# A change to a kernel

A Trainium2 kernel in raw Bass. Each change is traced through the code before it is run; then its result is given, and at the end why.

## The inputs

From the reference program:

~~~python
kernel_name = 'mk_decoder_postln_d2_seqx_r8_f597c8'
~~~

The reference program's inputs, by name, type and shape:

~~~text
x: float32 [32, 128, 128]
ctx_1024: float32 [32, 128, 128]
L0_attn_Wq: float32 [128, 2048]
L0_attn_Wk: float32 [128, 2048]
L0_attn_Wv: float32 [128, 2048]
L0_attn_Wo: float32 [2048, 128]
L0_attn_omega: float32 [16, 32]
L0_attn_mu_raw: float32 [16]
L0_attn_sigma_raw: float32 [16]
L0_attn_eta_raw: float32 [16]
L0_attn_gamma_raw: float32 [16]
L0_attn_tau: float32 [16]
L0_attn_nu_raw: float32 [16]
L0_xattn_igate_w: float32 [8, 384]
L0_xattn_igate_b: float32 [8]
L0_xattn_fgate_w: float32 [8, 384]
L0_xattn_fgate_b: float32 [8]
L0_xattn_ln_scale: float32 [128]
L0_ffn_gate_w: float32 [128, 8]
L0_ffn_gate_b: float32 [8]
L0_ffn_sh_w1: float32 [128, 512]
L0_ffn_sh_b1: float32 [512]
L0_ffn_sh_w2: float32 [512, 128]
L0_ffn_sh_b2: float32 [128]
L0_ffn_ew1: float32 [8, 128, 512]
L0_ffn_eb1: float32 [8, 512]
L0_ffn_ew2: float32 [8, 512, 128]
L0_ffn_eb2: float32 [8, 128]
L1_attn_Wqt: float32 [128, 32]
L1_attn_Wkt: float32 [128, 32]
L1_attn_Wqs: float32 [128, 96]
L1_attn_Wks: float32 [128, 96]
L1_attn_Wv: float32 [128, 128]
L1_attn_Wout: float32 [128, 128]
L1_attn_bout: float32 [128]
L1_attn_w_sigma: float32 [1]
L1_xattn_W: float32 [128, 256]
L1_xattn_b: float32 [128]
L1_ffn_gate_w: float32 [8, 128]
L1_ffn_lb_bias: float32 [8]
L1_ffn_expert_gate_w: float32 [8, 64, 128]
L1_ffn_expert_up_w: float32 [8, 64, 128]
L1_ffn_expert_down_w: float32 [8, 128, 64]
L1_ffn_shared_gate_w: float32 [128, 128]
L1_ffn_shared_up_w: float32 [128, 128]
L1_ffn_shared_down_w: float32 [128, 128]
~~~

## The kernel

This version passes the check below. Parts that the changes do not touch are left out, as marked.

~~~python
import math
from contextlib import ExitStack
import concourse.bass as bass
from concourse import mybir
B, N, D = 32, 128, 128
GB = 4
G = B // GB
W = GB * N
H0, DH0 = 16, 64
H1, DH1 = 8, 16
E0, I0 = 8, 512
CH = I0 // 128
# ... lines 13 to 17 left out
RING = 5
H2, DH2 = 16, 8
# ... lines 20 to 24 left out
NEG = -1.0e30
# ... lines 26 to 28 left out
def decoder(nc, a, out, x5_scratch, x5T_scratch, x_sorted, y_sorted):
# ... lines 30 to 34 left out
    with ExitStack() as ctx:
# ... lines 36 to 39 left out
        bank = [ctx.enter_context(nc.psum_tensor(f"bank{i}", [128, W], fp32)) for i in range(8)]
        def rows(ap, d=D):
            return ap[:, 0:GB * d].rearrange("p (b d) -> p b d", b=GB)
        work = sb("work", 128, 24 * W)
# ... lines 44 to 46 left out
        res = {name: sb("sb_" + name, *a[name].shape) for name in a
               if name not in streamed + phase2 + ("dist", "tramp", "wvT0", "wo0", "sel24")}
        res["dist"], res["tramp"] = wk[0][:, 0:N], wk[0][:, N:2 * N]
        res["sel24"] = work[0:72, 2 * W:4 * W].rearrange("p (h n) -> p h n", h=H1)
        sel24, m_parts = sb("sel24", 72, H1, 128, dtype=bf16), sb("m_parts", 72, W, dtype=bf16)
        res["wvT0"], res["wo0"] = (work[:, i * W:(i + 4) * W].rearrange("p (h d) -> p h d", h=H0) for i in (4, 8))
        for_tables = ("par", "cols", "tramp", "freq", "dist", "mask_ij")
        rest = [name for name in res if name not in for_tables]
        ident, dist, mask_ij, mask_ji, tramp, cols = (res[k] for k in
                                                      ("ident", "dist", "mask_ij", "mask_ji", "tramp", "cols"))
        sgn, top_rows, low_rows, ones_col = (cols[:, i:i + 1] for i in range(4))
        half_cols = cols[:, 40:72]
        head_mask1 = cols[:, 8:16]
        slot_mask = cols[:, 16:16 + SLOTS]
        rank = cols[:, 32:40]
        block_no = cols[0:1, 72:72 + BLOCKS]
        before, ones_sq = res["before"], res["ones_sq"]
        table_space = sb("table_space", 128, 6 * H0 * N)
        cosT, sinT, dec, dec_inv, wgt, bias_t = (
            table_space[:, i * H0 * N:(i + 1) * H0 * N].rearrange("p (h n) -> p h n", h=H0) for i in range(6))
        x5T_all, x5_all = (table_space[:, i * G * W:(i + 1) * G * W].rearrange("p (g n) -> p g n", g=G)
                           for i in range(2))
        late, at = {}, 2 * G * W
        for name in phase2:
            shape = a[name].shape
            size = shape[1] * shape[2]
            late[name] = table_space[0:shape[0], at:at + size].rearrange("p (k n) -> p k n", k=shape[1])
            at += size
        vo = sb("vo", 128, H0, D)
        par = res["par"]
        p_abs = wk[1][:, 0:4 * H0]
# ... lines 78 to 83 stand in the diff
        v1 = sb("v1", 128, GB, H1, DH1 + 1)
        act_row = [sb(f"act_row{i}", 128, GB, D) for i in range(2)]
        act_T, seq_T = sb("act_T", 128, W), sb("seq_T", 128, W)
        row_x = sb("row_x", 128, GB, D)
        resid_x, resid_a = rows(wk[13]), rows(wk[22])
        hid = [sb(f"hid{c}", 128, W)[:] for c in range(CH)]
        moe_bias, acc = sb("moe_bias", 128, GB, D), sb("acc", 128, GB, D)
        tok = sb("tok", 128, GB, D)
        w_ring = [sb(f"w_ring{i}", 128, 2 * I0 + CH) for i in range(RING)]
        x_quad, y_quad = ([sb(f"{n}_quad{i}", 128, GB, D) for i in range(2)] for n in ("x", "y"))
        xT_quad = [wk[4], wk[5]]
        y_back = [hid[2], hid[3]]
        head_ctx = [wk[2], wk[3]] + [x[:].rearrange("p b d -> p (b d)") for x in x_quad]
        class Norm:
            def __init__(self, name, like=None):
# ... lines 99 to 108 left out
        norm_rows = sb("norm_rows", 128, 2, N)
# ... lines 110 to 126 left out
        m2_parts = [m_parts, sb("m2_parts", 72, W, dtype=bf16)]
# ... lines 128 to 133 left out
        logit1, sel1 = sb("logit1", 128, G, GB, E1), sb("sel1", 128, G + 1, GB, E1)
# ... lines 135 to 138 left out
        loaded, loaded_first, tables, par_a, par_v = (sem(n) for n in (
            "loaded", "loaded_first", "tables", "par_a", "par_v"))
        in_x, in_ctx = sem("in_x"), sem("in_ctx")
        chain_v, chain_a = sem("chain_v"), sem("chain_a")
        q_proj, k_proj, v_proj = sem("q_proj"), sem("k_proj"), sem("v_proj")
# ... lines 144 to 149 left out
        fold, fold_sb, sums_inv, head_out = (sem(n) for n in ("fold", "fold_sb", "sums_inv", "head_out"))
# ... lines 151 to 188 left out
        def _(sp):
            for name in for_tables:
                sp.dma_start(res[name][:], a[name]).then_inc(loaded_first, 16)
            for name in rest:
                sp.dma_start(res[name][:], a[name]).then_inc(loaded, 16)
# ... lines 194 to 200 left out
            def quad_rows(scratch, q):
                return scratch[GB * q * N:(GB * q + quad_blocks(q)) * N].rearrange("(i p) d -> p i d", p=N)
# ... lines 203 to 235 left out
            sp.wait_ge(tables, 1)
            load_context(0)
            for q in range(LOAD):
                sp.dma_start(quad_rows(x_sorted, q), tok[:, 0:quad_blocks(q)]).then_inc(cleared, 16)
# ... lines 240 to 268 left out
        def _(dve):
            v = nc.vector
            count = [0]
            def link(ins):
                count[0] += 1
                ins.then_inc(chain_v, 1)
                dve.wait_ge(chain_v, count[0])
            def restart():
                dve.sem_clear(chain_v)
                count[0] = 0
            restart()
            dve.wait_ge(loaded_first, 16 * len(for_tables))
            v.scalar_tensor_tensor(p_abs[:], par[:, 0:64], -1.0, par[:, 0:64], ALU.mult, ALU.min).then_inc(par_v, 1)
            dve.wait_ge(par_a, 1)
            link(v.scalar_tensor_tensor(p_sp[:], par[:, 0:64], 0.0, p_abs[:], ALU.max, ALU.add))
            dve.wait_ge(par_a, 2)
            link(v.tensor_scalar(p_sig[:], p_sig[:], 1.0, None, ALU.add))
            link(v.reciprocal(p_sig[:], p_sig[:]))
# ... lines 287 to 293 stand in the diff
            link(v.scalar_tensor_tensor(amp, sig, 0.5, rmu, ALU.mult, ALU.mult))
            v.tensor_scalar(neg_amp, amp, -1.0, None, ALU.mult)
            link(v.tensor_tensor(base, eta, gam, ALU.add))
# ... lines 297 to 353 stand in the diff
                link(last)
                for b in range(GB):
                    last = v.bn_aggr(n.mv[:, b, :], n.st[:, b, :])
                last.then_inc(n.stats, 1)
            def norm_apply(n, g, i, src, dst, per=LNS, ahead=0):
                dve.wait_ge(n.ready, tally(g, ahead, per, i + 1))
                for b in range(GB):
                    last = v.tensor_scalar(dst[:, b], src[:, b], n.mv[:, b, 0:1], n.rstd[:, b:b + 1],
                                           ALU.subtract, ALU.mult)
                last.then_inc(n.out, 1)
            def norm(n, g, i, src, dst, per=LNS, ahead=0):
                norm_stats(n, src)
                norm_apply(n, g, i, src, dst, per, ahead)
            def inverse_root(n):
# ... lines 368 to 377 left out
            def bc(m):
                return m.unsqueeze(2).broadcast_to([128, m.shape[1], 8])
            def top2(p, oh1, oh2, m1, m2, t, r):
                rk = rank.unsqueeze(1).broadcast_to([128, m1.shape[1], 8])
# ... lines 382 to 390 left out
            bc_h = lambda t, h: t[:, h].unsqueeze(1).broadcast_to([128, GB, N])
            half = ((slice(0, DH0), slice(DH0, 128)), (slice(DH0, 128), slice(0, DH0)))
            def attn0_slot(s, g, d, rotated=None):
# ... lines 394 to 400 left out
                if s < H0:
                    for i, sm, dn in ((0, q_proj, q_parts), (2, k_proj, k_parts)):
# ... lines 403 to 408 left out
                        v.tensor_tensor(rows(wk[i]), rows(src), bc_h(cosT, s), ALU.mult)
                        for o, p in half:
                            last = v.tensor_tensor(rows(wk[i + 1][o]), rows(src[p]),
                                                   sinT[o, s].unsqueeze(1).broadcast_to([DH0, GB, N]), ALU.mult)
                        last.then_inc(dn, 1)
                h = s - 2
                if 0 <= h < H0:
# ... lines 416 to 418 left out
                    for b in range(GB):
                        last = v.scalar_tensor_tensor(M[:, b], dec_inv[:, h], nrm[:, h % 2, b:b + 1],
                                                      M[:, b], ALU.mult, ALU.add)
                    link(last)
                    v.scalar_tensor_tensor(M, M, 0.0, bc_h(wgt, h), ALU.min, ALU.mult).then_inc(maha, 1)
                h = s - 3
                if 0 <= h < H0:
# ... lines 426 to 428 left out
                    link(v.scalar_tensor_tensor(rows(wk[12]), rows(bank[4 + h % 2]), coef[:, h:h + 1],
                                                bc_h(bias_t, h), ALU.mult, ALU.add))
# ... lines 431 to 436 left out
            one_row = cols[0:8, 3:4].broadcast_to([8, N])
            def gates_forget(g, d):
                dve.wait_ge(in_ctx, tally(g, d, 32, 32))
                b_f = res["gate_b"][32:40, :]
                v.tensor_copy(v1[:, :, :, 0:DH1], wk[23][:].rearrange("p (b h d) -> p b h d", b=GB, h=H1))
# ... lines 442 to 444 left out
            def gates_scan(g, d):
                b_i = res["gate_b"][0:8, :]
                dve.wait_ge(gate_a, tally(g, d, 1, 1))
                link(v.scalar_tensor_tensor(logf[:], logf[:], 0.0, e_g[:], ALU.min, ALU.subtract))
                for b in range(GB):
                    c = slice(b * N, b * N + N)
# ... lines 451 to 454 left out
            def gates_max(g, d):
                dve.wait_ge(gate_rows, tally(g, d, 1, 1))
                for b in range(GB):
                    c = slice(b * N, b * N + N)
                    last = v.tensor_tensor_scan(m_g[:, c], one_row, a_g[:, c], -3.0e38, ALU.mult, ALU.max)
                link(last)
            def gates_parts(g, d):
                link(v.tensor_copy(m_parts[0:8, :], m_g[:]))
                link(v.tensor_tensor(logf[:], m_g[:], m_parts[0:8, :], ALU.subtract))
                link(v.tensor_copy(m_parts[32:40, :], logf[:]))
                v.tensor_tensor(m_parts[64:72, :], logf[:], m_parts[32:40, :], ALU.subtract).then_inc(gate_max, 1)
# ... lines 466 to 469 left out
            def scale_q2(g):
                dve.wait_ge(qkv2, g * 3 + 2)
                v.tensor_scalar(q2, bank[0][:], q_scale[:], None, ALU.mult).then_inc(q2_sb, 1)
            def xattn(g, d):
# ... lines 474 to 509 left out
                for i in range(2):
                    last = v.tensor_tensor(hr[:, 2 * i:2 * i + 2], nv[i][:, :, :, 0:DH1],
                                           rden[:, 2 * i:2 * i + 2].unsqueeze(3).broadcast_to([128, 2, H1, DH1]),
# ... lines 513 to 517 left out
                link(v.tensor_tensor(resid_x, resid_x, res["ln_scale"][:].unsqueeze(1).broadcast_to([128, GB, D]),
# ... lines 519 to 525 left out
                norm_apply(norm_x, g, 2, resid_x, tok, ahead=d)
# ... lines 527 to 530 left out
            def router_softmax(g, d):
                dve.wait_ge(rt_logit, tally(g, d, 1, 1))
                link(v.tensor_tensor(pr, bank[7][:, 0:32].rearrange("p (b e) -> p b e", b=GB),
                                     res["gate_b0"][:].unsqueeze(1).broadcast_to([128, GB, E0]), ALU.add))
# ... lines 535 to 552 left out
            def sort_tokens(g, d):
                dve.wait_ge(ranks, tally(g, d, 1, 1))
                rank_in, count = bank[5][:, 0:GB * E0].rearrange("p (b e) -> p b e", b=GB), bank[5][:, 32:40]
                link(v.tensor_scalar(nblk[:], count, 1.0 / N, 0.498, ALU.mult, ALU.add))
                link(v.tensor_scalar(nblk[:], nblk[:], MAGIC, None, ALU.add))
                link(v.tensor_scalar(nblk[:], nblk[:], -MAGIC, None, ALU.add))
                link(v.tensor_tensor_scan(blk_end[:], ones_col.broadcast_to([128, E0]), nblk[:], 0.0,
                                          ALU.mult, ALU.add))
                v.tensor_tensor(past[:], block_no.unsqueeze(2).broadcast_to([1, BLOCKS, E0]),
                                blk_end[0:1].unsqueeze(1).broadcast_to([1, BLOCKS, E0]), ALU.is_ge)
# ... lines 563 to 566 left out
                v.scalar_tensor_tensor(slot[:], blk_base[:].unsqueeze(1).broadcast_to([128, GB, E0]), float(N), rank_in,
# ... lines 568 to 578 left out
            def take_rows(q, g):
# ... lines 580 to 582 left out
                n = quad_blocks(q) * N
# ... lines 584 to 590 left out
            def combine(g):
                dve.wait_ge(gathered, g * (TOPK * GB * 16) + TOPK * GB * 16)
                dve.wait_ge(moe_acc, g + 1)
                for k in range(TOPK):
                    for b in range(GB):
                        last = v.scalar_tensor_tensor(acc[:, b], rows(y_back[k])[:, b], weight[:, k, b:b + 1],
                                                      acc[:, b], ALU.mult, ALU.add)
                    link(last)
            def heads_and_experts(g, d, heads, experts, tail):
                between = {}
                if tail:
                    between = {0: lambda: tail_out(g, d - 2), 2: lambda: centre_of(norm_t, g, 2, d - 2)}
                for s in range(H0 + 5):
                    if heads:
# ... lines 605 to 610 stand in the diff
                        tail_mix(g, d - 2)
                    if tail and s == 3:
                        tail_logits(g, d - 2)
                if experts:
                    take_rows(0, g)
                    add_shared(g)
                    take_block(0, g)
                    take_block(1, g)
                    take_rows(1, g)
                if heads:
                    attn0_sum(g, d)
                    dve.wait_ge(attn_out, tally(g, d, 1, 1))
                    norm_stats(norm_x, resid_a)
                if experts:
# ... lines 625 to 628 left out
                if experts:
# ... lines 630 to 632 left out
                if experts:
# ... lines 634 to 636 left out
                if experts:
# ... lines 638 to 642 left out
                if experts:
# ... lines 644 to 646 left out
                if experts:
# ... lines 648 to 650 left out
                if experts:
# ... lines 652 to 656 left out
                if experts:
# ... lines 658 to 663 left out
            def attn1(g, more):
                def split_max(i):
                    P = m2_parts[i]
# ... lines 667 to 683 left out
                v.tensor_scalar(cbc[:], csum[:].unsqueeze(2).broadcast_to([128, GB, N]), 1.0 / N, None,
# ... lines 685 to 701 left out
            def tail_logits(g, d):
                dve.wait_ge(rl_logit, tally(g, d, 1, 1))
                v.tensor_tensor(logit1[:, bass.ds(g + d, 1)].rearrange("p g b e -> p (g b) e"),
                                bank[7][:, 0:GB * E1].rearrange("p (b e) -> p b e", b=GB),
                                res["lb_bias"][:].unsqueeze(1).broadcast_to([128, GB, E1]),
# ... lines 707 to 744 left out
            link(v.tensor_tensor(sel1[:, 0:G].rearrange("p g b e -> p (g b) e"), oh1, oh2, ALU.add))
# ... lines 746 to 749 left out
            v.tensor_reduce(router_sum[:, 0], sel1[:, 0:G].rearrange("p g b e -> p e (g b)"), X, ALU.add)
# ... lines 751 to 799 left out
        def _(act):
            count = [0]
            def link(ins):
                count[0] += 1
                ins.then_inc(chain_a, 1)
                act.wait_ge(chain_a, count[0])
            def restart():
                act.sem_clear(chain_a)
                count[0] = 0
            def fn(o, i, f, **k):
                return nc.scalar.activation(o, i, f, **k)
            restart()
            act.preload_act_table_set("natural_log_exp_and_others")
            act.wait_ge(par_v, 1)
# ... lines 814 to 833 stand in the diff
                fn(n.rstd[:], n.ln[:], ACT.Exp, scale=-0.5).then_inc(n.ready, 1)
            def norm_tail(g, i, src_bank, dst, d=0):
                norm(norm_t, g, i, ahead=d)
                act.wait_ge(centred, tally(g, d, 2, i))
                for b in range(GB):
                    last = fn(dst[:, b], rows(src_bank)[:, b], ACT.Identity, bias=centre[:, b:b + 1],
                              scale=norm_t.rstd[:, b:b + 1])
                last.then_inc(norm_t.out, 1)
            def t_to_T(g, i, src_bank, d=0):
                act.wait_ge(t_tr, tally(g, d, LNS, i + 1))
                fn(seq_T[:], src_bank[:], ACT.Copy).then_inc(t_T_sb, 1)
            def attn0_slot(s, g, d):
                n = lambda k: tally(g, d, H0, k)
                def square(h):
                    act.wait_ge(qk_rot, tally(g, d, 2 * H0, 2 * h + 2))
                    fn(wk[8][:], wk[4 + h % 2][:], ACT.Square)
                    fn(wk[9][:], wk[6 + h % 2][:], ACT.Square).then_inc(squares, 1)
# ... lines 851 to 853 left out
                if 0 <= h < H0:
# ... lines 855 to 858 left out
                    for b in range(GB):
                        last = fn(P[:, b], rows(wk[12])[:, b], ACT.Exp, bias=negmax[:, h % 2, b:b + 1],
# ... lines 861 to 865 left out
                if 0 <= h < H0:
# ... lines 867 to 869 left out
                    fn(wk[16 + h % 3][:], bank[2][:], ACT.Copy).then_inc(v_sb, 1)
                h = s - 6
                if 0 <= h < H0:
# ... lines 873 to 875 left out
                    fn(wk[19 + h % 2][:], bank[prob_T_bank(h)][:], ACT.Copy).then_inc(prob_T_sb, 1)
                h = s - 1
                if 0 <= h < H0:
                    act.wait_ge(norm_sums, n(h + 1))
                    fn(norm_rows[:].rearrange("p t n -> p (t n)"), bank[3][:, 0:2 * N], ACT.Copy).then_inc(norm_sums_sb, 1)
                    act.wait_ge(norms, n(h + 1))
                    fn(nrm[:, h % 2, :].rearrange("p (r t) -> p t r", t=2),
                       bank[3][:, 2 * N:4 * N].rearrange("p (t r w) -> p t r w", t=2, r=4)[:, :, :, 0],
                       ACT.Copy).then_inc(norms_sb, 1)
                h = s - 2
                if 0 <= h < H0:
                    act.wait_ge(maha, n(h + 1))
                    fn(bank[4 + h % 2][:], bank[4 + h % 2][:], ACT.Ln, bias=1.0).then_inc(log_done, 1)
            def mask_k2(g):
                act.wait_ge(qkv2, g * 3 + 1)
                for n in range(SLOTS):
                    fn(k2[n], bank[1][:], ACT.Copy, scale=slot_mask[:, n:n + 1]).then_inc(k2_masked, 1)
            def attn0_T(g, d):
                act.wait_ge(stored, tally(g, d, 32, -16) if d else 16)
                act.wait_ge(x_tr, tally(g, d, 2, 1))
                fn(seq_T[:], bank[1][:], ACT.Copy).then_inc(x_T_sb, 1)
            def gates_forget(g, d):
                act.wait_ge(gate_v, tally(g, d, 1, 1))
                link(fn(gate[1][:], gate[0][:], ACT.Exp))
                fn(gate[1][:], gate[1][:], ACT.Ln, bias=res["cols"][0:8, 6:7]).then_inc(gate_a, 1)
            def gates_total(g, d):
                act.wait_ge(gate_T, tally(g, d, 1, 1))
                fn(eM[:].rearrange("p b h -> p (b h)"), bank[0][:, 0:GB * H1], ACT.Exp, scale=-1.0).then_inc(gate_eM, 1)
            def xattn(g, d):
                for h in range(H1):
                    act.wait_ge(arg_done, tally(g, d, H1, h + 1))
                    fn(wk[h % 2][:], wk[h % 2][:], ACT.Exp).then_inc(dmat, 1)
# ... lines 908 to 915 left out
                fn(act_T[:], bank[6][:], ACT.Copy).then_inc(x_T_sb, 1)
            def gelus(j, g, last=False):
                if j < 2:
                    for c in (2 * j, 2 * j + 1):
                        act.wait_ge(up, g * UPS + c + 1)
                        fn(hid[c], bank[3 + c % 2][:], ACT.Gelu_apprx_tanh, bias=res["b_up"][:, c:c + 1]).then_inc(gelu, 1)
                else:
# ... lines 923 to 925 left out
                    for c in range(CH):
                        fn(hid[i % 4][:, c * N:c * N + N], bank[3 + i % 2][:, c * N:c * N + N], ACT.Gelu_apprx_tanh,
                           bias=w_ring[i % RING][:, 2 * I0 + c:2 * I0 + c + 1]).then_inc(gelu, 1)
                if last:
                    act.preload_act_table_set("natural_log_exp_and_others")
            def heads_and_experts(g, d, heads, experts, tail):
# ... lines 932 to 941 left out
                for s in range(DRAIN, DRAIN + len(IN_SLOT)):
                    if heads and s < H0 + 6:
                        attn0_slot(s, g, d)
                    if experts:
                        for j in IN_SLOT[s - DRAIN]:
                            gelus(j, g)
                if experts:
# ... lines 949 to 951 left out
                if experts:
# ... lines 953 to 955 left out
                if experts:
# ... lines 957 to 960 left out
            def router_exp(g, d):
                act.wait_ge(rt_v, tally(g, d, 1, 1))
                fn(rt[4][:], rt[3][:], ACT.Exp).then_inc(rt_a, 1)
            def choices(g, d):
                act.wait_ge(rt_wT, tally(g, d, 1, 1))
                fn(wexpT, bank[3][0:8, :], ACT.Copy).then_inc(rt_wT_sb, 1)
            def attn1(g, more):
                act.wait_ge(qkv2, g * 3 + 3)
                act.wait_ge(v2_clear, g + 1)
                for b in range(GB):
                    v_spread = v2[:, b].rearrange("p (r n) w -> p r (n w)", r=QUADS)
                    for n in range(SLOTS):
                        last = fn(v_spread[:, :, 40 * n:40 * n + DH2],
                                  bank[2][:, b * D:b * D + D].rearrange("p (r n w) -> p r n w", r=QUADS, n=SLOTS)[:, :, n],
                                  ACT.Copy)
# ... lines 976 to 978 left out
                for n in range(SLOTS):
# ... lines 980 to 982 left out
                    for r in range(QUADS):
                        k = 4 * n + r
                        fn(prob2[k % 8], ring2[(16 + k) % 6][:], ACT.Exp).then_inc(p2, 1)
                act.wait_ge(sums2, g + 1)
                link(fn(rden2, bank[7][:], ACT.Ln))
                fn(rden2, rden2, ACT.Exp, scale=-1.0).then_inc(sums2_inv, 1)
# ... lines 989 to 1015 left out
            fn(work[:, 0:B * E1], logit1[:].rearrange("p g b e -> p (g b e)"), ACT.Exp, scale=-1.0).then_inc(rl_a, 1)
            act.wait_ge(selT_ps, 1)
            fn(selT[:], bank[6][0:8, :], ACT.Copy).then_inc(selT_sb, 1)
            def ffn1(g, d, before):
                restart()
                for p in range(BLK):
                    if p == PAIRS:
                        act.wait_ge(selT_ps, tally(g, d, 1, 2))
                        fn(selT[:], bank[6][0:8, :], ACT.Copy).then_inc(selT_sb, 1)
# ... lines 1025 to 1028 left out
                    if before and p == 2:
                        act.preload_act_table_set("natural_log_exp_and_others")
# ... lines 1031 to 1034 left out
            act.preload_act_table_set("natural_log_exp_and_others")
            norm(norm_f, G - 1, 0, per=1)
        @block.gpsimd
        def _(pool):
            q = nc.gpsimd
            def load_x(g, ahead=0):
                for name, tile in (("x_T", x_T[:]), ("x_row", x_row[:].rearrange("p b d -> p (b d)"))):
                    q.dma_start(tile, a[name][bass.ds(g + ahead, 1)].rearrange("g p n -> (g p) n")).then_inc(in_x, 16)
            def attn0_slot(s, g, d):
# ... lines 1044 to 1050 left out
                if 0 <= h < H0:
# ... lines 1052 to 1054 left out
                    q.tensor_tensor(rows(wk[(22, 10)[h % 2]]), ident[:].unsqueeze(1).broadcast_to([128, GB, N]),
                                    nrm[:, h % 2, 4:8].unsqueeze(2).broadcast_to([128, GB, N]),
# ... lines 1057 to 1061 left out
                if 0 <= h < H0:
                    pool.wait_ge(sums_inv, n(h + 1))
                    P = rows(wk[13 + h % 3])
                    q.tensor_tensor(P, P, rsum[:, h % 2, :].unsqueeze(2).broadcast_to([128, GB, N]),
                                    ALU.mult).then_inc(prob, 1)
            def scatter(g, i):
                q.indirect_dma_start(x_sorted, bass.IndirectOffsetOnAxis(ap=slot_id[:, i:i + 1], axis=0),
                                     tok[:, i % GB], None).then_inc(scattered, 16)
# ... lines 1070 to 1075 left out
            def xattn(g, d):
                pool.wait_ge(in_ctx, tally(g, d, 32, 32))
                pool.wait_ge(gate_max, tally(g, d, 1, 1))
                for h in range(H1):
# ... lines 1080 to 1085 left out
                    q.tensor_tensor(head_ctx[h % 4], ctx_T[:], head_mask1[:, h:h + 1].broadcast_to([128, W]),
# ... lines 1087 to 1093 left out
                q.tensor_tensor(moe_bias[:], tok[:],
                                res["b_sh"][:].unsqueeze(1).broadcast_to([128, GB, D]), ALU.add).then_inc(xb_done, 1)
                pool.wait_ge(xb_done, tally(g, d, 2, 1))
                q.tensor_tensor(moe_bias[:], moe_bias[:], tok[:], ALU.add).then_inc(xb_done, 1)
            def attn1(g):
                pool.wait_ge(norm_t.out, g * LNS + 1)
                q.tensor_tensor(rows(with_bout), act_row[0][:], res["bout"][:].unsqueeze(1).broadcast_to([128, GB, D]),
                                ALU.add).then_inc(in_bias, 1)
            def tail(g, d):
                pool.wait_ge(norm_t.out, tally(g, d, LNS, 2))
                q.tensor_tensor(rows(with_xb), act_row[1][:], res["xb"][:].unsqueeze(1).broadcast_to([128, GB, D]),
                                ALU.add).then_inc(in_bias, 1)
            def heads(g, d, with_tail, experts=True):
                for s in range(H0 + 5):
                    if experts and s == 3:
                        pool.wait_ge(slots_in, g + 1)
                    attn0_slot(s, g, d)
                    if with_tail and s == 0:
                        tail(g, d - 2)
# ... lines 1113 to 1123 stand in the diff
            heads(0, 1, False)
            pool.wait_ge(attn_out, 2)
            load_x(0, 2)
            xattn(0, 1)
            attn1(0)
            for g in range(1, G - 1):
                heads(g, 1, True)
                pool.wait_ge(attn_out, g + 2)
                load_x(g, 2)
                xattn(g, 1)
                attn1(g)
            tail(G - 1, -1)
            pool.wait_ge(slots_in, G)
            for i in range(TOPK * GB):
# ... lines 1138 to 1143 left out
            tail(G - 1, 0)
            pool.wait_ge(sums_done, 1)
            for g in range(0, G + 1):
                q.tensor_copy(sel[:], sel1[:, bass.ds(g, 1)].rearrange("p g b e -> p (g b) e")).then_inc(sel_here, 1)
                pool.wait_ge(selT_ps, g + 1)
        @block.tensor
        def _(pe):
            def mm(o, l, r, start=True, stop=True):
                return nc.tensor.matmul(o, l, r, start=start, stop=stop, skip_group_check=True)
            def transposes(dst, src, sem_out):
                for b in range(GB):
                    last = nc.tensor.transpose(rows(dst)[:, b], src[:, b], ident[:])
                last.then_inc(sem_out, 1)
            pe.wait_ge(loaded_first, 16 * len(for_tables))
# ... lines 1158 to 1166 stand in the diff
                mm(bank[0][:], res["wq0"][:, h], x_T[:]).then_inc(q_proj, 1)
            def keys_of(h, g, d):
                if h > 0:
                    pe.wait_ge(k_parts, tally(g, d, H0, h))
                mm(bank[1][:], res["wk0"][:, h], x_T[:]).then_inc(k_proj, 1)
            def norm_sums_of(h, g, d):
                n = lambda k: tally(g, d, H0, k)
                pe.wait_ge(squares, n(h + 1))
                if h > 0:
                    pe.wait_ge(norms_sb, n(h))
                for r in range(4):
                    last = mm(bank[3][32 * r:32 * r + 32, 0:2 * N], half_cols,
                              wk[8 + r // 2][:, r % 2 * 2 * N:r % 2 * 2 * N + 2 * N])
                last.then_inc(norm_sums, 1)
            def norms_of(h, g, d):
                pe.wait_ge(norm_sums_sb, tally(g, d, H0, h + 1))
                for t in range(2):
                    last = nc.tensor.transpose(bank[3][:, (2 + t) * N:(3 + t) * N], norm_rows[:, t], ident[:])
                last.then_inc(norms, 1)
            def scores_of(h, g, d):
# ... lines 1187 to 1191 left out
                mm(S[:], dec[:, h], wk[(22, 10)[h % 2]][:], stop=False)
# ... lines 1193 to 1196 left out
            def values_of(h, g, d):
                if h >= 1:
                    pe.wait_ge(v_sb, tally(g, d, H0, h))
                for b in range(GB):
                    last = mm(rows(bank[2])[:, b], rows(x_T)[:, b], vo[:, h], start=b == 0)
# ... lines 1202 to 1220 left out
            def experts_up(j, g, d, heads):
                if j < 2:
                    for c in (2 * j, 2 * j + 1):
# ... lines 1224 to 1229 left out
                        mm(bank[3 + c % 2][:], res["w_up"][:, c * N:c * N + N], act_T[:]).then_inc(up, 1)
# ... lines 1231 to 1237 left out
                for c in range(CH):
                    last = mm(bank[3 + i % 2][:, c * N:c * N + N], w[:, c * N:c * N + N],
                              rows(xT_quad[i // GB % 2])[:, i % GB], start=c == 0)
                last.then_inc(up, 1)
            def experts_down(j, g, d, heads):
                if j < 2:
                    if j == 0 and heads:
                        pe.wait_ge(prob_T_sb, tally(g, d, H0, H0 - 5))
                    if j == 0:
                        pe.wait_ge(rt_wT_sb, g + 1)
                        for b in range(GB):
                            mm(rows(bank[6])[:, b], wexpT[:, b * N:b * N + N], res["b_down"][:], start=b == 0, stop=False)
                    for c in (2 * j, 2 * j + 1):
                        pe.wait_ge(gelu, g * GELUS + c + 1)
                        for b in range(GB):
                            last = mm(rows(bank[6])[:, b], rows(hid[c])[:, b], res["w_down"][:, c],
# ... lines 1254 to 1263 left out
                for c in range(CH):
                    pe.wait_ge(gelu, g * GELUS + CH + i * CH + c + 1)
                    last = mm(rows(bank[y_bank(i)])[:, i % GB], rows(hid[i % 4])[:, c],
                              w_ring[i % RING][:, I0 + c * N:I0 + c * N + N], start=c == 0, stop=c == CH - 1)
# ... lines 1268 to 1284 left out
            def choices_T(g, d):
                pe.wait_ge(rt_w, tally(g, d, 1, 1))
                for b in range(GB):
                    last = nc.tensor.transpose(bank[3][0:8, b * N:b * N + N], wexp[:, b], ident[:])
                last.then_inc(rt_wT, 1)
            def heads_and_experts(g, d, heads, experts, tail):
                def unit(j):
                    if experts and j < UNITS:
                        experts_up(j, g, d, heads)
                    if experts and j > 0:
                        experts_down(j - 1, g, d, heads)
                    if experts and j in (0, 4, 8, 12):
                        rows_T(j // 4, g, d, heads)
                for s in range(H0 + 7):
                    if experts and s == 1:
                        pe.wait_ge(rt_wT_sb, g + 1)
                    if experts and s == 3:
                        pe.wait_ge(rank_read, g + 1)
                    if tail and s == 7:
                        pe.wait_ge(rl_v, tally(g, d - 2, 1, 1))
                    if heads and s < H0:
                        queries_of(s, g, d)
                        keys_of(s, g, d)
                    if tail and s == 0:
                        tail_out(g, d - 2)
                    if tail and s == 1:
# ... lines 1311 to 1316 stand in the diff
                        values_of(s - 5, g, d)
                    if heads and 0 <= s - 7 < H0 - 1:
                        add_head(s - 7, g, d)
                    if heads and 0 <= s - 2 < H0:
                        scores_of(s - 2, g, d)
                    if heads and 0 <= s - 6 < H0:
                        transpose_probs(s - 6, g, d)
                    if heads and 0 <= s - 1 < H0:
                        norm_sums_of(s - 1, g, d)
                    if heads and s - 7 == H0 - 1:
                        add_head(s - 7, g, d)
                    if tail and s == 2:
                        tail_T(g, d - 2)
                    if tail and s == 3:
# ... lines 1331 to 1350 left out
            gw = res["gate_w"]
# ... lines 1352 to 1361 left out
            def gate_columns(dst, src, sem_out):
                for b in range(GB):
                    last = mm(dst[:, b * H1:b * H1 + H1], src[:, b * N:b * N + N], ident[0:8, 0:8], start=b == 0)
# ... lines 1365 to 1371 left out
            def project2(g, beside_norms):
# ... lines 1373 to 1375 left out
                mm(bank[1][:], res["wk2"][:], seq_T[:]).then_inc(qkv2, 1)
                mm(bank[0][:], res["wq2"][:], seq_T[:]).then_inc(qkv2, 1)
                if beside_norms:
                    pe.wait_ge(norm_x.stats, g * LNS + LNS + 2)
                for b in range(GB):
                    last = mm(rows(bank[2])[:, b], rows(seq_T)[:, b], res["wv2"][:], start=b == 0)
                last.then_inc(qkv2, 1)
            def xattn(g, d):
# ... lines 1384 to 1386 left out
                for s in range(H1 + 2):
                    if s < H1:
# ... lines 1389 to 1392 left out
                        mm(bank[4 + s % 2][:], sel24[:, s], m_parts[:]).then_inc(mx_bc, 1)
# ... lines 1394 to 1403 left out
                    if h >= 0:
                        pe.wait_ge(c_done, n1(h + 1))
                        for b in range(GB):
                            last = mm(nv[b // 2][:, b % 2, h, :], rows(wk[4 + h % 2])[:, b], v1[:, b, h, :],
                                      start=h == 0 and b % 2 == 0)
                        last.then_inc(num, 1)
            def tokens_T(g, d):
                pe.wait_ge(norm_x.out, tally(g, d, LNS, 3))
                transposes(bank[6], tok, x_tr)
            def router_logits(g, d):
                pe.wait_ge(x_T_sb, tally(g, d, 2, 2))
                for b in range(GB):
                    last = mm(bank[7][:, b * E0:b * E0 + E0], rows(act_T)[:, b], res["gw0"][:], start=b == 0)
                last.then_inc(rt_logit, 1)
            def attn1(g, logits_read, more):
# ... lines 1419 to 1443 left out
                def scores2_T(n):
# ... lines 1445 to 1448 left out
                    for r in range(QUADS):
                        mm(ring2[(16 + 4 * n + r) % 6][:], sel24[:, (n % 2) * 4 + r], m2_parts[n // 2][:], stop=False)
# ... lines 1451 to 1456 left out
                def heads2(n):
# ... lines 1458 to 1460 left out
                    for r in range(QUADS):
                        last = mm(bank[7][32 * r:32 * r + 32, :], res["ones2"][:, n], prob2[(4 * n + r) % 8],
# ... lines 1463 to 1491 left out
            def tail_out(g, d):
# ... lines 1493 to 1495 left out
                for b in range(GB):
                    last = mm(rows(bank[2])[:, b], rows(ctx2)[:, b], res["wout2"][:], start=False)
                last.then_inc(y2, 1)
                pe.wait_ge(ctx_mean, tally(g, d, 1, 1))
                for b in range(GB):
                    mm(rows(bank[6])[:, b], cbc[:, b], res["w2x"][:], start=b == 0, stop=False)
            def tail_mix(g, d):
# ... lines 1503 to 1505 left out
                for b in range(GB):
                    mm(rows(bank[6])[:, b], rows(seq_T)[:, b], res["w1x"][:], start=False, stop=False)
# ... lines 1508 to 1512 left out
            def tail_logits(g, d):
                pe.wait_ge(t_T_sb, tally(g, d, LNS, 3))
                for b in range(GB):
                    last = mm(bank[7][:, b * E1:b * E1 + E1], rows(seq_T)[:, b], res["gw1"][:], start=b == 0)
# ... lines 1517 to 1550 left out
            def transpose_choices(k):
                pe.wait_ge(sel_here, k)
                for b in range(GB):
                    last = nc.tensor.transpose(bank[6][0:8, b * N:b * N + N], sel[:, b], ident[:])
# ... lines 1555 to 1589 left out
def layouts(inp):
    import numpy as np
    f = {k: np.asarray(v) for k, v in inp.items()}
    c = np.ascontiguousarray
    def row_groups(x):
        return c(x.reshape(G, GB, N, D).transpose(0, 2, 1, 3).reshape(G, N, W))
    def T_groups(x):
        return c(x.reshape(G, GB, N, D).transpose(0, 3, 1, 2).reshape(G, D, W))
    def pad(groups):
        return c(np.concatenate([groups, groups[:1]]))
    def tile(v):
        return c(np.tile(v.reshape(1, -1), (128, 1)))
    def heads(w, parts):
        r = w.reshape(D, 2, H0, DH0)
        return c(np.stack([r[:, p] for p in parts], 2).reshape(D, H0, len(parts) * DH0))
    def spread(i_gate, f_gate, shape):
        r = np.zeros((40,) + shape[1:], i_gate.dtype)
        r[0:8], r[32:40] = i_gate.reshape(shape), f_gate.reshape(shape)
        return r
    i = np.arange(128)
    f32 = np.float32
# ... lines 1611 to 1617 stand in the diff
    cols[:, 72:] = np.arange(BLOCKS)
    e = np.arange(8)
    a = dict(
        x_row=pad(row_groups(f["x"])), x_T=pad(T_groups(f["x"])),
        ctx_row=row_groups(f["ctx_1024"]), ctx_T=T_groups(f["ctx_1024"]),
        ident=np.eye(128, dtype=f32),
        dist=np.abs(i[:, None] - i).astype(f32),
        mask_ij=np.where(i[:, None] >= i, 0, NEG).astype(f32),
        mask_ji=np.where(i[:, None] <= i, 0, NEG).astype(f32),
        tramp=c(np.tile(i.astype(f32), (128, 1))),
        cols=cols,
        par=tile(np.concatenate([f["L0_attn_" + k] for k in
                                 ("sigma_raw", "eta_raw", "gamma_raw", "nu_raw", "tau", "mu_raw")]
                                + [f["L1_attn_w_sigma"]])),
        freq=c(np.tile(f["L0_attn_omega"].T, (4, 1))),
        wq0=heads(f["L0_attn_Wq"], (0, 1)), wk0=heads(f["L0_attn_Wk"], (0, 1)),
        wvT0=c(f["L0_attn_Wv"].T.reshape(2, H0, DH0, D).transpose(0, 2, 1, 3).reshape(128, H0, D)),
        wo0=c(f["L0_attn_Wo"].reshape(2, H0, DH0, D).transpose(0, 2, 1, 3).reshape(128, H0, D)),
# ... lines 1636 to 1638 left out
        sel24=c(np.broadcast_to(-1.0 * (np.arange(72)[:, None] % 32 == e)[:, :, None], (72, 8, 128)).astype(f32)),
# ... lines 1640 to 1643 left out
        w_routed=c(np.concatenate([f["L0_ffn_ew1"],
                                   f["L0_ffn_ew2"].reshape(E0, CH, 128, D).transpose(0, 2, 1, 3).reshape(E0, 128, CH * D),
                                   f["L0_ffn_eb1"].reshape(E0, CH, 128).transpose(0, 2, 1)], 2)),
        before=(i[:, None] < i).astype(f32), ones_sq=np.ones((128, 128), f32),
        b_sh=tile(f["L0_ffn_sh_b2"]), b_down=c(f["L0_ffn_eb2"]),
        wq2=c(np.concatenate([f["L1_attn_Wqt"], f["L1_attn_Wqs"]], 1)),
        wk2=c(np.concatenate([f["L1_attn_Wkt"], f["L1_attn_Wks"]], 1)),
        ones2=c(np.broadcast_to(np.arange(32) // DH2 == np.arange(SLOTS)[:, None], (128, SLOTS, 32)).astype(f32)),
# ... lines 1652 to 1654 left out
        w_g1=c(np.concatenate([f["L1_ffn_expert_gate_w"].reshape(E1 * I1, D), f["L1_ffn_shared_gate_w"]])
               .reshape(BLK, 128, D).transpose(2, 0, 1)),
        w_u1=c(np.concatenate([f["L1_ffn_expert_up_w"].reshape(E1 * I1, D), f["L1_ffn_shared_up_w"]])
               .reshape(BLK, 128, D).transpose(2, 0, 1)),
        w_d1=c(np.concatenate([f["L1_ffn_expert_down_w"].transpose(0, 2, 1).reshape(E1 * I1, D),
                               f["L1_ffn_shared_down_w"].T]).reshape(BLK, 128, D).transpose(1, 0, 2)),
        sel2=c(np.broadcast_to((e[:, None, None] == (2 * np.arange(PAIRS)[:, None] + (i // 64))), (8, PAIRS, 128))
# ... lines 1662 to 1664 left out
def kernel(**inputs):
# ... lines 1666 to 1671 left out
    out = nc.dram_tensor("out", (B, N, D), fp32, kind="ExternalOutput").ap()
    x5 = nc.dram_tensor("x5_scratch", (G, 128, W), fp32, kind="Internal").ap()
    x5T = nc.dram_tensor("x5T_scratch", (G, 128, W), fp32, kind="Internal").ap()
    xs, ys = (nc.dram_tensor(n + "_sorted", (BLOCKS * N, D), fp32, kind="Internal").ap() for n in "xy")
# ... lines 1676 to 1678 left out
~~~

## The check

Each version is built for the chip and then run in the instruction-level simulator with its race detector on. The run must end, and the outputs must be finite and agree with the reference within bounds. A version can fail by a data race, a semaphore race, a deadlock, NaN or inf, wrong values, a read of memory that it has not written, or a refusal by the build. The simulator fills memory that was never written with NaN and refuses most reads of bytes that still belong to an earlier tile. The race detector takes semaphore waits and drains, with what follows from them, as order. Queue order serves between TensorE's matmuls and transposes, except in the row-tile case below; on another engine it does not order a compute instruction's write after an earlier compute instruction's read, whatever the distance. It also counts as data races, when nothing orders them, two engines on one PSUM bank and 32-partition quadrant, reads included; two matmuls from different row tiles of one tiling mode into one bank and quadrant; and two Pool instructions in which different Q7 cores both read or both write the same 16 partitions, the cores being counted from each operand's start partition. A wait on an engine's compute instruction covers its earlier compute instructions. Most reads of SBUF or PSUM bytes last written under another tensor's name are refused, padding included.

## Change 1, to the kernel above

~~~diff
--- before.py
+++ after.py
@@ -78,6 +78,7 @@
         p_sp = sb("p_sp", 128, 4 * H0)
         p_sig = sb("p_sig", 128, H0 + 1)
         p_col = sb("p_col", 128, 7, H0)
+        neg_mu, coef, amp, neg_amp, base, rmu, rnu = (p_col[:, i, :] for i in range(7))
         q_scale = sb("q_scale", 128, 1)
         ang, turns, red = (work[:, i * W:(i + 4) * W].rearrange("p (h n) -> p h n", h=H0) for i in (12, 16, 20))
         x_row, x_T, ctx_T = sb("x_row", 128, GB, D), sb("x_T", 128, W), sb("ctx_T", 128, W)
@@ -287,7 +288,6 @@
             sig, eta, gam, nu = (p_sp[:, 16 * i:16 * i + 16] for i in range(4))
             tau = par[:, 64:80]
             mu = p_sig[:, 0:H0]
-            neg_mu, coef, amp, neg_amp, base, rmu, rnu = (p_col[:, i, :] for i in range(7))
             link(v.tensor_scalar(mu, mu, 1.0e-4, None, ALU.add))
             v.tensor_scalar(neg_mu, mu, -1.0, None, ALU.mult)
             link(v.reciprocal(rmu, mu))
@@ -297,57 +297,47 @@
             link(v.tensor_tensor(base, base, amp, ALU.add))
             link(v.scalar_tensor_tensor(coef, nu, float(DH0), tau, ALU.add, ALU.mult))
             link(v.tensor_scalar(coef, coef, -0.5, None, ALU.mult))
-            sc = DH2 ** -0.5
-            link(v.tensor_scalar(q_scale[:], p_sig[:, H0:H0 + 1], -sc, None, ALU.mult))
-            link(v.tensor_tensor(q_scale[:], q_scale[:], top_rows, ALU.mult))
-            link(v.scalar_tensor_tensor(q_scale[:], low_rows, sc, q_scale[:], ALU.mult, ALU.add))
             for h in range(H0):
                 last = v.tensor_scalar(dec[:, h], dist[:], neg_mu[:, h:h + 1], -30.0, ALU.mult, ALU.max)
             last.then_inc(par_v, 1)
-            MAGIC, C1, C2 = 12582912.0, 6.28125, 0.0019350051879882812
-            C3 = 2 * math.pi - C1 - C2
+            MAGIC, C1 = 12582912.0, 6.28125
+            C2 = 2 * math.pi - C1
             PI = 3.1415925
-            for h in range(H0):
-                last = v.tensor_scalar(ang[:, h], tramp[:], res["freq"][:, h:h + 1], None, ALU.mult)
-            link(last)
             dve.wait_ge(par_a, 3)
-            link(v.tensor_tensor(bias_t[:], dec[:], dec_inv[:], ALU.mult))
-            link(v.tensor_scalar(bias_t[:], bias_t[:], -1.0, 2.0, ALU.mult, ALU.add))
-            link(v.tensor_tensor(dec_inv[:], dec_inv[:], bias_t[:], ALU.mult))
-            link(v.tensor_tensor(bias_t[:], dec[:], dec[:], ALU.mult))
-            for h in range(H0):
-                last = v.tensor_scalar(bias_t[:, h], bias_t[:, h], neg_amp[:, h:h + 1], base[:, h:h + 1],
-                                       ALU.mult, ALU.add)
-            last.then_inc(par_v, 1)
             link(v.tensor_scalar(turns, ang, 1 / (2 * math.pi), MAGIC, ALU.mult, ALU.add))
             link(v.tensor_scalar(turns, turns, -MAGIC, None, ALU.add))
             link(v.scalar_tensor_tensor(red, turns, -C1, ang, ALU.mult, ALU.add))
             link(v.scalar_tensor_tensor(red, turns, -C2, red, ALU.mult, ALU.add))
-            link(v.scalar_tensor_tensor(red, turns, -C3, red, ALU.mult, ALU.add))
-            link(v.tensor_scalar(red, red, PI, -PI, ALU.min, ALU.max))
-            v.tensor_scalar(turns, red, math.pi / 2, -2 * math.pi, ALU.is_gt, ALU.mult).then_inc(par_v, 1)
-            dve.wait_ge(par_v, 4)
-            link(v.scalar_tensor_tensor(turns, red, math.pi / 2, turns, ALU.add, ALU.add))
-            v.tensor_scalar(turns, turns, PI, -PI, ALU.min, ALU.max).then_inc(par_v, 1)
+            v.tensor_scalar(red, red, PI, -PI, ALU.min, ALU.max).then_inc(par_v, 1)
+            dve.wait_ge(par_v, 3)
+            v.scalar_tensor_tensor(turns, red, -1.0, red, ALU.mult, ALU.min).then_inc(par_v, 1)
+            dve.wait_ge(par_a, 4)
+            link(v.tensor_tensor(wgt[:], dec[:], dec_inv[:], ALU.mult))
+            link(v.tensor_scalar(wgt[:], wgt[:], -1.0, 2.0, ALU.mult, ALU.add))
+            v.tensor_tensor(dec_inv[:], dec_inv[:], wgt[:], ALU.mult).then_inc(par_v, 1)
             link(v.reciprocal(rnu, nu))
             link(v.tensor_scalar(rnu, rnu, -2.0, None, ALU.mult))
-            v.memset(v1[:], 1.0)
-            v.memset(m_parts[:], 0.0)
-            v.memset(m2_parts[1][:], 0.0)
-            v.memset(sel1[:, G], 0.0)
-            v.memset(tok[:], 0.0)
-            dve.wait_ge(par_a, 4)
-            for h in range(H0):
-                last = v.scalar_tensor_tensor(wgt[:, h], dec[:, h], rnu[:, h:h + 1], wgt[:, h], ALU.mult, ALU.mult)
-            link(last)
-            mask_b = mask_ij[:].unsqueeze(1).broadcast_to([128, H0, N])
-            link(v.scalar_tensor_tensor(bias_t[:], bias_t[:], -0.5 * DH0, mask_b, ALU.mult, ALU.add))
             dve.wait_ge(loaded, 16 * len(rest))
-            v.tensor_copy(sel24[:], res["sel24"])
+            link(v.tensor_copy(sel24[:], res["sel24"]))
             v.tensor_tensor(res["gate_w"][:, 1], res["gate_w"][:, 1], res["gate_w"][:, 2], ALU.add)
-            dve.wait_ge(par_a, 6)
-            v.tensor_scalar(sinT[:], sinT[:], sgn, None, ALU.mult).then_inc(tables, 1)
-            dve.wait_ge(tables, 1)
+            dve.wait_ge(fold, 4)
+            dve.wait_ge(par_a, 7)
+            def decay_tables():
+                sc = DH2 ** -0.5
+                link(v.tensor_scalar(q_scale[:], p_sig[:, H0:H0 + 1], -sc, None, ALU.mult))
+                link(v.tensor_tensor(q_scale[:], q_scale[:], top_rows, ALU.mult))
+                link(v.scalar_tensor_tensor(q_scale[:], low_rows, sc, q_scale[:], ALU.mult, ALU.add))
+                v.memset(v1[:], 1.0)
+                v.memset(m_parts[:], 0.0)
+                v.memset(m2_parts[1][:], 0.0)
+                v.memset(sel1[:, G], 0.0)
+                v.memset(tok[:], 0.0).then_inc(tables, 1)
+                dve.wait_ge(par_a, 8)
+                for h in range(H0):
+                    last = v.scalar_tensor_tensor(wgt[:, h], dec[:, h], rnu[:, h:h + 1], wgt[:, h], ALU.mult, ALU.mult)
+                link(last)
+                mask_b = mask_ij[:].unsqueeze(1).broadcast_to([128, H0, N])
+                link(v.scalar_tensor_tensor(bias_t[:], bias_t[:], -0.5 * DH0, mask_b, ALU.mult, ALU.add))
             def norm_stats(n, src):
                 for b in range(GB):
                     last = v.bn_stats(n.st[:, b, :], src[:, b])
@@ -605,6 +595,8 @@
                         attn0_slot(s, g, d, between.get(s))
                     elif s in between:
                         between[s]()
+                    if g == 0 and not experts and s == 0:
+                        decay_tables()
                     if tail and s == 0:
                         centre_of(norm_t, g, 1, d - 2)
                     if tail and s == 1:
@@ -814,20 +806,28 @@
             link(fn(p_abs[:], p_abs[:], ACT.Exp))
             fn(p_abs[:], p_abs[:], ACT.Ln, bias=1.0).then_inc(par_a, 1)
             fn(p_sig[:], par[:, 80:97], ACT.Exp, scale=-1.0).then_inc(par_a, 1)
+            for h in range(H0):
+                last = fn(ang[:, h], tramp[:], ACT.Copy, scale=res["freq"][:, h:h + 1])
+            last.then_inc(par_a, 1)
             act.wait_ge(par_v, 2)
-            link(fn(dec_inv[:], dec[:], ACT.Exp, scale=-1.0))
-            fn(dec[:], dec[:], ACT.Exp).then_inc(par_a, 1)
+            fn(dec_inv[:], dec[:], ACT.Exp, scale=-1.0)
+            link(fn(dec[:], dec[:], ACT.Exp))
+            fn(bias_t[:], dec[:], ACT.Square).then_inc(par_a, 1)
+            act.wait_ge(par_a, 4)
+            for h in range(H0):
+                last = fn(bias_t[:, h], bias_t[:, h], ACT.Ln, scale=neg_amp[:, h:h + 1], bias=base[:, h:h + 1])
+            last.then_inc(par_a, 1)
             act.wait_ge(par_v, 3)
-            link(fn(bias_t[:], bias_t[:], ACT.Ln))
+            fn(sinT[:], red, ACT.Sin, scale=sgn).then_inc(par_a, 1)
+            act.wait_ge(par_v, 4)
+            fn(cosT[:], turns, ACT.Sin, bias=cols[:, 7:8]).then_inc(par_a, 1)
+            act.preload_act_table_set("natural_log_exp_and_others")
+            act.wait_ge(par_v, 5)
+            act.wait_ge(par_a, 5)
             fn(wgt[:], bias_t[:], ACT.Exp, scale=-1.0).then_inc(par_a, 1)
-            act.wait_ge(par_v, 4)
-            fn(sinT[:], red, ACT.Sin).then_inc(par_a, 1)
-            act.wait_ge(par_v, 5)
-            fn(cosT[:], turns, ACT.Sin).then_inc(par_a, 1)
-            act.preload_act_table_set("natural_log_exp_and_others")
             for c in range(4):
                 act.wait_ge(fold, c + 1)
-                fn(vo[:, 4 * c:4 * c + 4].rearrange("p h d -> p (h d)"), bank[c][:], ACT.Copy).then_inc(fold_sb, 1)
+                fn(vo[:, 4 * c:4 * c + 4].rearrange("p h d -> p (h d)"), bank[4 + c][:], ACT.Copy).then_inc(fold_sb, 1)
             def norm(n, g, i, per=LNS, ahead=0):
                 act.wait_ge(n.stats, tally(g, ahead, per, i + 1))
                 link(fn(n.ln[:], n.mv[:, :, 1], ACT.Ln, bias=res["cols"][:, 5:6]))
@@ -1113,11 +1113,11 @@
                     if experts and 3 <= s < 3 + TOPK * GB // 2:
                         scatter(g, 2 * s - 6)
                         scatter(g, 2 * s - 5)
+            load_x(0)
             pool.wait_ge(loaded_first, 16 * len(for_tables))
             pool.wait_ge(loaded, 16 * len(rest))
-            load_x(0)
+            heads(0, 0, False, False)
             pool.wait_ge(cleared, 16 * LOAD)
-            heads(0, 0, False, False)
             pool.wait_ge(attn_out, 1)
             load_x(1)
             xattn(0, 0)
@@ -1158,9 +1158,8 @@
             pe.wait_ge(loaded, 16 * len(rest))
             for c in range(4):
                 for h in range(4 * c, 4 * c + 4):
-                    last = mm(rows(bank[c])[:, h % 4], res["wvT0"][:, h], res["wo0"][:, h], start=h % 4 == 0)
+                    last = mm(rows(bank[4 + c])[:, h % 4], res["wvT0"][:, h], res["wo0"][:, h], start=h % 4 == 0)
                 last.then_inc(fold, 1)
-            pe.wait_ge(fold_sb, 4)
             def queries_of(h, g, d):
                 if h > 0:
                     pe.wait_ge(q_parts, tally(g, d, H0, h))
@@ -1311,6 +1310,8 @@
                         tail_mix(g, d - 2)
                     if heads and s == H0 + 6:
                         gates_of_context(g, d)
+                    if g == 0 and not experts and s == 2:
+                        pe.wait_ge(fold_sb, 4)
                     if heads and 0 <= s - 2 < H0:
                         norms_of(s - 2, g, d)
                     if heads and 0 <= s - 5 < H0:
@@ -1611,7 +1612,7 @@
     cols = np.zeros((128, 72 + BLOCKS), f32)
     cols[:, 0] = np.where((i < 64) == (i % 64 < 32), -1, 1)
     cols[:, 1], cols[:, 2] = i < H2T * DH2, i >= H2T * DH2
-    cols[:, 3], cols[:, 40:72], cols[:, 5], cols[:, 6] = 1, -0.5, 1e-5, 1
+    cols[:, 3], cols[:, 40:72], cols[:, 5], cols[:, 6], cols[:, 7] = 1, -0.5, 1e-5, 1, np.pi / 2
     cols[:, 8:16] = (i[:, None] // DH1 == np.arange(H1)) * DH1 ** -0.5
     cols[:, 16:20] = i[:, None] % 32 // DH2 == np.arange(SLOTS)
     cols[:, 32:40] = 8 - np.arange(8)
~~~

### Trace

1. Hunks in order.
 - The `p_col` views (`neg_mu` … `rnu`) are defined earlier.
 - DVE setup is rewritten. `ang`, the `bias_t` product and Ln, and the `sgn` scaling leave DVE. `wgt` becomes the scratch for the reciprocal refinement. `q_scale`, the memsets, `wgt` and the mask move into `decay_tables`. There are new waits on `fold` 4 and `par_a` 7 and 8.
 - `decay_tables()` is called after DVE slot 0 of the first pass.
 - ACT setup gains `ang`, Square, Ln with pointer scale and bias, Sin with `sgn`, and Sin with `cols[:, 7:8]`. The link moves from the `dec_inv` Exp to the `dec` Exp. The vo copies read `bank[4 + c]`.
 - Pool issues `load_x(0)` first, and the `cleared` wait moves after the first `heads`.
 - PE folds into banks 4–7, and the `fold_sb` wait moves to s == 2.
 - Host data sets `cols[:, 7]` to pi/2.

2. `par_a` count. Ln `p_abs` is 1, `p_sig` is 2, the last `ang` is 3, Square is 4, the last `bias_t` Ln is 5, `sinT` is 6, `cosT` is 7 and `wgt` is 8. DVE waits for 1, 2, 3, 4, 7 and 8. ACT waits for 4 and 5 itself. All increments come from ACT alone, in order, and each threshold names the right producer.

3. `par_v` count. `p_abs` is 1, the last `dec` is 2, the `red` clip is 3, `turns` is 4 and the refined `dec_inv` is 5. ACT waits for 1, 2, 3, 4 and 5. Could there be a cycle? ACT reaches `par_a` 3 after only `par_v` 1, and `par_a` 4 after `par_v` 2. DVE gives 3 and 4 after `par_a` 3, and 5 after `par_a` 4. ACT reaches 8 after `par_v` 5 without needing `decay_tables`. No cycle appears.

4. `ang` on ACT: `fn(ang[:, h], tramp[:], ACT.Copy, scale=res["freq"][:, h:h + 1])`. Are its inputs loaded? ACT has waited for `par_v` 1, which DVE posts after `loaded_first`, and both names are in `for_tables`. A Copy with a `[128,1]` scale is already used by `mask_k2`. DVE reads `ang` only after `par_a` 3.

5. The `dec` pair after `act.wait_ge(par_v, 2)`:
 `fn(dec_inv[:], dec[:], ACT.Exp, scale=-1.0)`
 `link(fn(dec[:], dec[:], ACT.Exp))`
 The first instruction reads all 2048 elements per partition of `dec` (16 heads by 128). The second writes those same bytes in place. Is there a wait between them? Formerly the first was wrapped in `link`, so ACT waited for its completion on `chain_a` before the second. Now the first carries no increment, and the only wait comes after the second instruction. That wait orders the Square behind the `dec` write, which is a different pair. The checker states that on an engine other than TensorE, queue order does not order a write after an earlier read. The later `par_a` and `chain_a` waits all come after the overwrite and cannot order it behind the read. So a write after read on `dec` is unordered on every schedule.

6. Square and Ln: `fn(bias_t[:], dec[:], ACT.Square)` reads `dec` after the link. `act.wait_ge(par_a, 4)` precedes the in-place Ln. The Ln's `neg_amp` and `base` come from DVE before `par_v` 2, with a link on `base` after `neg_amp` was issued. The value is ln(base − amp·dec²), the same as before.

7. Sine and cosine. `sinT` is sin(sgn·red), which equals sgn·sin(red). `turns` becomes min(−red, red) = −|red|, and adding pi/2 gives cos(red) with an argument inside [−pi/2, pi/2]. `cols[:, 7]` sits between 6 and 8:16 and is free in the printed assignments. `red` is written with `par_v` 3, and DVE waits for 3 before reading it. Merging C2 and C3 leaves about one fp32 rounding of 0.0019 per turn, which is small.

8. Refinement: `wgt` = dec·dec_inv is linked, then 2 − wgt is linked, then `dec_inv` posts `par_v` 5. `dec_inv` and the updated `dec` are both covered by `par_a` 4. ACT overwrites `wgt` only after `par_v` 5, and it reads `bias_t` after `par_a` 5. DVE then waits for `par_a` 8 before using `wgt` or changing `bias_t`, so ACT's read of `bias_t` is closed.

9. Workspace reuse. DVE slot 0 writes wk[0] to wk[3]. `tramp` there is last read before `par_a` 3. `dist` is read by instructions covered by later links, and `sel24` staging is read by a linked copy. `wvT0` and `wo0` in wk[4..11] are read by PE, and DVE waits for `fold` 4. `red` and `turns` are read by Sin before `par_a` 7. These reads close with `dve.wait_ge(par_a, 7)` and `dve.wait_ge(fold, 4)`.

10. PSUM. The fold fills banks 4–7, each a full 512 fp32. Slots 0 and 1 on PE print banks 0, 1 and 3 only. `scores_of` first touches bank 4 at s = 2, after `pe.wait_ge(fold_sb, 4)`. `values_of` reads `vo` at s = 5, also behind that wait. ACT makes the copies before its slots, so no hang arises here.

11. `tables` is posted by the `tok` memset, in order behind the other memsets, and SP waits for 1 before it loads context and stores `tok`. By then DVE has passed `fold` 4 and `par_a` 7. On Pool, `load_x(0)` writes the dedicated tensors `x_T` and `x_row`. The `cleared` wait still precedes the second pass, where the scatters are issued. The bodies of several slot functions are left out, and the verdict does not rest on them.

12. Weighing. Counts, values, PSUM and workspace reuse all hold in the printed lines. The one fault is the lost link between ACT's read of `dec` into `dec_inv` and the in-place Exp over `dec`. It is met during setup, before any output, and does not depend on the schedule. The expected failure is a data race on `dec`.

Verdict before the run: it fails with a data race (chance of passing: 6 in 100).

### Result

The version passed the check. It also gave the right result on a Trainium2 chip.

## Why change 1 passed

A near version failed with a data race:

~~~text
RaceCondition: Single-core race (core 0)
WRITE(work) without proper synchronization with prior op READ(work) which is DVE instruction #41, but this WRITE is only synchronized with DVE instructions through #40.
Prior Instruction I-2123 : DVE TensorCopy wait:S[loaded]>=480 out=[dt.bfloat16@sel24_set:[[1024, 72], [1, 1024]]] in=[dt.float32@work_set+1024:[[12288, 72], [1, 1024]]] 
Current Instruction I-2133 : DVE TensorTensor wait:S[k_proj]>=1 out=[dt.float32@work_set+1024:[[12288, 128], [1, 512]]] in=[dt.float32@bank1_set:[[512, 128], [1, 512]], dt.float32@table_space_set:[[12288, 128], [0, 4], [1, 128]]] op=AluOpType.mult 
~~~

From that version to this one:

~~~diff
--- before.py
+++ after.py
@@ -319,5 +319,5 @@
             link(v.tensor_scalar(rnu, rnu, -2.0, None, ALU.mult))
             dve.wait_ge(loaded, 16 * len(rest))
-            v.tensor_copy(sel24[:], res["sel24"])
+            link(v.tensor_copy(sel24[:], res["sel24"]))
             v.tensor_tensor(res["gate_w"][:, 1], res["gate_w"][:, 1], res["gate_w"][:, 2], ALU.add)
             dve.wait_ge(fold, 4)
~~~

The easiest place to break is the staging of `sel24` in `work`. The DVE copy reads `work` from element 1024, the `2 * W` of `res["sel24"]`. DVE slot 0 then writes the same place, `rows(wk[i])` with i = 2, after `k_proj`.

Before the change, `.then_inc(tables, 1)` on the last DVE instruction and `dve.wait_ge(tables, 1)` covered the copy. The change removes that pair from this place, and the links in `decay_tables()` run only after slot 0. `dve.wait_ge(fold, 4)` and `dve.wait_ge(par_a, 7)` count PE and ACT work, and say nothing of this DVE read.

`link(v.tensor_copy(sel24[:], res["sel24"]))` closes it, since DVE waits on `chain_v` for the copy itself. Without the link the run named exactly this pair: READ(work) by DVE #41, and a write synchronized only through #40. The deciding rule comes from the stated check and the message: DVE queue order does not order a write after an earlier read.

The unlinked `fn(dec_inv[:], dec[:], ACT.Exp, scale=-1.0)` before `link(fn(dec[:], dec[:], ACT.Exp))` was accepted. Likely the detector's record of ACT's read is renewed by the second Exp, which reads `dec` itself; the DVE write in the message does not read `work`. No run isolates this. The chip run gave the right result.

The trace in hindsight. Step 5 went wrong. It quoted the unlinked `dec_inv` Exp and the in-place Exp over `dec`, applied the rule about a write after an earlier read, and called the race certain "on every schedule". The quoted rule does point that way, so the suspicion was fair. What was assumed is that the rule also bites where the overwriting instruction reads the very bytes it writes, in the same order. The printed lines show that difference: the second Exp has `dec[:]` as both input and output. That called for a much less certain forecast, though the exact treatment by the detector remains an inference.

Step 12 repeated the certainty. Step 9 did close the real risk, "`sel24` staging is read by a linked copy", but in one clause. It did not note that the removed `dve.wait_ge(tables, 1)` had been the old protection, or that `fold` and `par_a` could not replace it. The counts of `par_a` to 8 and `par_v` to 5 stand. Step 1 has a slip that does not affect the verdict: it says that the `bias_t` Ln leaves DVE, but the removed line `link(fn(bias_t[:], bias_t[:], ACT.Ln))` was already on ACT. What left DVE is the product and the scaling by `neg_amp` and `base`, which the new Ln takes as scale and bias.

To carry over. When a setup wait is moved past the first loop slot, list each same-engine read of staging space it covered and find a completion wait on that read before the space is overwritten. Treat an in-place elementwise write after a read of the same bytes as a separate, less certain case.
